# A change to a kernel

A Trainium2 kernel in raw Bass. Each change is traced through the code before it is run; then its result is given, and at the end why.

## The inputs

From the reference program:

~~~python
kernel_name = 'mk_lm_tower_d4_tok_ids512_r4_46eee4'
~~~

The reference program's inputs, by name, type and shape:

~~~text
x: int32 [2, 1024]
L0_tok_feature_table: float32 [121, 37]
L0_tok_special_embed: float32 [4, 128]
L0_tok_W1: float32 [37, 64]
L0_tok_b1: float32 [64]
L0_tok_W2: float32 [64, 128]
L0_tok_b2: float32 [128]
L0_attn_Wq: float32 [128, 128]
L0_attn_bq: float32 [128]
L0_attn_Wk: float32 [128, 128]
L0_attn_bk: float32 [128]
L0_attn_Wv: float32 [128, 128]
L0_attn_bv: float32 [128]
L0_ffn_fc1_w: float32 [512, 128]
L0_ffn_fc1_b: float32 [512]
L0_ffn_fc2_w: float32 [64, 512]
L0_ffn_fc2_b: float32 [64]
L1_attn_w_attn: float32 [128, 1544]
L1_attn_w_proj: float32 [512, 128]
L1_ffn_ln_g: float32 [128]
L1_ffn_ln_b: float32 [128]
L1_ffn_w_r: float32 [8, 128]
L1_ffn_b_r: float32 [8]
L1_ffn_W1: float32 [8, 128, 512]
L1_ffn_b1: float32 [8, 512]
L1_ffn_W2: float32 [8, 512, 128]
L1_ffn_b2: float32 [8, 128]
L2_attn_w_qkv: float32 [384, 128]
L2_attn_w_proj: float32 [128, 128]
L2_attn_b_proj: float32 [128]
L2_ffn_pos_w: float32 [128, 1, 3]
L2_ffn_pos_b: float32 [128]
L2_ffn_qkv_w: float32 [384, 128]
L2_ffn_qkv_b: float32 [384]
L2_ffn_wo_w: float32 [128, 128]
L2_ffn_wo_b: float32 [128]
L3_attn_Lambda_re: float32 [64]
L3_attn_Lambda_im: float32 [64]
L3_attn_B: float32 [64, 128, 2]
L3_attn_C: float32 [128, 64, 2]
L3_attn_D: float32 [128]
L3_attn_log_step: float32 [64]
L3_ffn_gate_w: float32 [128, 16]
L3_ffn_gate_b: float32 [16]
L3_ffn_shared_w1: float32 [128, 192]
L3_ffn_shared_b1: float32 [192]
L3_ffn_shared_w2: float32 [96, 128]
L3_ffn_shared_b2: float32 [128]
L3_ffn_shared_act: float32 [5]
L3_ffn_expert_w1: float32 [16, 128, 192]
L3_ffn_expert_b1: float32 [16, 192]
L3_ffn_expert_w2: float32 [16, 96, 128]
L3_ffn_expert_b2: float32 [16, 128]
L3_ffn_expert_act: float32 [16, 5]
~~~

## The kernel

This version passes the check below. Parts that the changes do not touch are left out, as marked.

~~~python
from contextlib import ExitStack
import numpy as np
import concourse.bass as bass
from concourse import mybir
F32 = mybir.dt.float32
I32 = mybir.dt.int32
ACT = mybir.ActivationFunctionType
ALU = mybir.AluOpType
AX = mybir.AxisListType
P = 128
D = 128
B = 2
S = 1024
N = B * S
TILES = N // P
CH = S // P
VOC = 121
EPS = 1e-5
BANK = 512
BIG = 1.0e30
FROM = 1
def signals(nc, m, prefix):
    def sem(name):
        m.signals.append(nc.alloc_semaphore(prefix + name))
        return m.signals[-1]
# ... lines 26 to 36 left out
RET_H, RET_D = 8, 64
CONST_COLS = {"ident": 128, "interp": 128, "pairmean": 128, "one": 128, "sel8": 8 * 128, "ropecos": S, "ropesin": S,
              "expand": 256, "pid": 1, "quarter": 4, "lower8": 64, "lower16": 256}
def constants():
    out = {}
    out["ident"] = np.eye(P, dtype=np.float32)
    half, pos = D // 2, np.linspace(0.0, 1.0, D, dtype=np.float32) * np.float32(D // 2 - 1)
# ... lines 44 to 69 left out
def layernorm(nc, m, name, src, dst, dstT, gain=None, shift=None):
    with ExitStack() as ctx:
# ... lines 72 to 74 left out
        sem = signals(nc, m, f"{name}_")
# ... lines 76 to 106 left out
        def _(pe):
            for t in range(TILES):
                pe.wait_ge(normed, t + 1)
                ins = pe.transpose(ps[:, t // 4, (t % 4) * P:(t % 4 + 1) * P], dst[:, t, :], m.ident)
# ... lines 111 to 113 left out
        def _(act):
            for g in range(TILES // 4):
# ... lines 116 to 121 left out
def load_stage(nc, m, w):
    with ExitStack() as ctx:
        def raw(name, shape, dt=F32):
            return ctx.enter_context(nc.sbuf_tensor(f"raw_{name}", shape, dt))
        sem = signals(nc, m, "")
# ... lines 127 to 137 left out
        sp_loads = [
            (m.consts[:, :], w["consts"]),
            (m.ids[:, :], w["x"].rearrange("(o b) n -> o (b n)", o=1).broadcast_to([P, N])),
# ... lines 141 to 182 left out
        def _(pe):
            pe.wait_ge(w_first, 16 * len(sp_loads))
            for i, (src, dst) in enumerate(jobs):
# ... lines 186 to 190 left out
                pe.transpose(ps[0:r, i % 8, 0:c], src, m.ident[0:c, 0:c]).then_inc(turned, 1)
def stage_l0_tables(nc, m, w):
    with ExitStack() as ctx:
        def sb(name, shape, dt=F32):
            return ctx.enter_context(nc.sbuf_tensor(f"l0_{name}", shape, dt))
        sem = signals(nc, m, "l0_")
# ... lines 197 to 209 left out
        ps_q = ctx.enter_context(nc.psum_tensor("l0_ps_q", [P, BANK], F32))
# ... lines 211 to 214 left out
        pe_step, act_step, dve_step, pool_step, special = (sem(x) for x in ("pe", "act", "dve", "pool", "special"))
        v_ones = sem("v_ones")
# ... lines 217 to 219 left out
        def _(pe):
            pe.transpose(ps_a[0:37, 0:VOC], m.feat[:, :], m.ident[0:VOC, 0:VOC]).then_inc(pe_step, 1)
# ... lines 222 to 228 left out
            pe.transpose(ps_e[:, 0:VOC], emb_n[:, :], m.ident[0:VOC, 0:VOC]).then_inc(pe_step, 1)
# ... lines 230 to 240 left out
            for b in range(B):
                pe.wait_ge(act_step, 8 + b)
                pe.transpose(ps_f[0:VOC, b * VOC:(b + 1) * VOC], prob[:, b, :], m.ident[0:VOC, 0:VOC]).then_inc(pe_step, 1)
# ... lines 244 to 290 left out
        def _(dve):
            steps = [0]
            def link(ins):
                steps[0] += 1
                ins.then_inc(dve_step, 1)
                dve.wait_ge(dve_step, steps[0])
# ... lines 297 to 314 left out
            for b in range(B):
                ins = dve.tensor_scalar(diag[:, b, :], m.ident[0:VOC, 0:VOC], absent[:, b:b + 1], None, ALU.mult)
# ... lines 317 to 320 left out
            dve.memset(v[:, D:D + 1], 1.0).then_inc(v_ones, 1)
            link(dve.tensor_copy(v[:, 0:D], ps_v[0:VOC, 0:D]))
            dve.wait_ge(v_ones, 1)
# ... lines 324 to 336 left out
def stage_l0_ffn(nc, m, w):
    NP = N // 2
    with ExitStack() as ctx:
        def sb(name, shape, dt=F32):
            return ctx.enter_context(nc.sbuf_tensor(f"l0f_{name}", shape, dt))
        sem = signals(nc, m, "l0f_")
# ... lines 343 to 355 left out
        def _(pe):
# ... lines 357 to 377 left out
            for t in range(TILES):
# ... lines 379 to 398 left out
        def _(dve):
# ... lines 400 to 407 left out
            for g in range(TILES // 4):
                dve.wait_ge(out_ready, g + 1)
                dve.tensor_copy(m.h[:, 4 * g:4 * g + 4, :], ps_o[:, g % 2, :].rearrange("p (t d) -> p t d", t=4)).then_inc(out_done, 1)
GATE_BIAS = 6.906768
HD = RET_H * RET_D
WIDE_PER_HEAD = 9
def stage_l1_attn(nc, m, w):
    layernorm(nc, m, "ln_l1a", m.h, m.xn, m.xnT)
    with ExitStack() as ctx:
# ... lines 417 to 423 stand in the diff
        r.keyfade = sb("keyfade", [P, B, CH, CH, RET_H])
        r.v = sb("v", [P, TILES, RET_H, RET_D + 1])
        r.wswap = sb("wswap", [P, 2 * HD])
        l1_gates(nc, m, r)
        l1_heads(nc, m, r)
def l1_gates(nc, m, r):
    with ExitStack() as ctx:
# ... lines 431 to 437 stand in the diff
        ps_l = ctx.enter_context(nc.psum_tensor("l1g_ps_l", [P, 2, BANK], F32))
        gates_ready, dve_step, act_step, pe_step = sem("gates_ready"), sem("dve_step"), sem("act_step"), sem("pe_step")
        v_ready, v_done, v_ones = sem("v_ready"), sem("v_done"), sem("v_ones")
        swapped = sem("swapped")
        block = ctx.enter_context(nc.Block())
# ... lines 443 to 467 stand in the diff
            pool.tensor_scalar(swap[:, :, 0], pairs[:, :, 1], -1.0, None, ALU.mult).then_inc(swapped, 1)
            pool.tensor_copy(swap[:, :, 1], pairs[:, :, 0]).then_inc(swapped, 1)
        @block.scalar
        def _(act):
            act.wait_ge(dve_step, 2)
            act.activation(u[:, :], w1[:, :], ACT.Exp, scale=-1.0).then_inc(act_step, 1)
            act.wait_ge(dve_step, 3)
            act.activation(lw[:, :], w1[:, :], ACT.Ln).then_inc(act_step, 1)
            for t in range(TILES):
                act.wait_ge(v_ready, t + 1)
                act.activation(r.v[:, t, :, 0:RET_D], ps_v[:, t % 2, :].rearrange("p (h d) -> p h d", h=RET_H), ACT.Copy)\
# ... lines 479 to 482 left out
            kf = r.keyfade[:, :, :, :, :].rearrange("p b j i h -> p (b j i h)")
            act.activation(kf, kf, ACT.Exp, scale=0.5).then_inc(act_step, 1)
        @block.vector
        def _(dve):
            steps = [0]
            def link(ins):
                steps[0] += 1
# ... lines 490 to 496 stand in the diff
            dve.wait_ge(act_step, 2)
            link(dve.tensor_scalar(w1[:, :], w1[:, :], -1.0, 1e-30, ALU.add, ALU.max))
            link(dve.reciprocal(w1[:, :], w1[:, :]))
# ... lines 500 to 508 stand in the diff
            dve.wait_ge(pe_step, 2)
            link(dve.tensor_copy(r.Lfirst[:, :, :].rearrange("p t h -> p (t h)"), ps_l[:, 1, 0:TILES * RET_H]))
            link(dve.tensor_tensor(gap[:, :, :], r.Lcol[:, :, :], r.Lfirst[:, :, :], ALU.subtract))
            for b in range(B):
                tiles = slice(b * CH, (b + 1) * CH)
                for j in range(CH):
                    ins = dve.tensor_tensor(r.keyfade[:, b, j, :, :], r.Lfirst[:, tiles, :],
# ... lines 516 to 519 left out
            dve.wait_ge(act_step, 4)
            link(dve.tensor_scalar(kf, kf, float(RET_D) ** -0.5, None, ALU.mult))
def l1_heads(nc, m, r):
    WIDE = WIDE_PER_HEAD * RET_H + CH // 2
    YJOBS = 4 * RET_H + CH // 2
    ROPES = 16
    OFF = [sum(CH - 1 - k for k in range(j)) * P for j in range(CH)]
    with ExitStack() as ctx:
# ... lines 528 to 534 stand in the diff
        decay = sb("decay", [P, 2, S])
        ty = sb("ty", [P, 2, RET_D + 1])
# ... lines 537 to 552 stand in the diff
            for h in range(RET_H):
                yield "scores", h
                if h % 2 == 1 and h < RET_H - 1:
                    yield "rope", h // 2 + 1
                if h >= 1:
                    yield "values", h - 1
            yield "values", RET_H - 1
# ... lines 560 to 565 stand in the diff
                def rope(hp):
                    for n in range(4):
                        job, kind, half = 4 * hp + n, n // 2, n % 2
                        cols = slice(kind * HD + hp * P, kind * HD + (hp + 1) * P)
                        x = m.xnT[:, bass.ds(b * S + half * BANK, BANK)]
                        pe.wait_ge(a_used, FROM + b * ROPES + job)
                        pe.matmul(ab[:, 0, :], m.w_attn[:, cols], x, start=True, stop=True).then_inc(a_filled, 1)
                        pe.wait_ge(b_used, FROM + b * ROPES + job)
# ... lines 574 to 589 stand in the diff
                    for i in range(CH):
                        t = slice(i * P, (i + 1) * P)
                        ins = pe.matmul(wide[:, slot, t], k[:, t], q[:, t], start=True, stop=True)
                    ins.then_inc(wide_filled, 1)
                    for j in range(CH - 1):
                        job += 1
                        slot = job % 2
                        pe.wait_ge(wide_free[slot], FROM + b * (WIDE // 2) + job // 2)
                        width = (CH - 1 - j) * P
                        for c in range(0, width, BANK):
                            n = min(BANK, width - c)
                            t0 = (j + 1) * P + c
                            ins = pe.matmul(wide[:, slot, c:c + n], k[:, j * P:(j + 1) * P], q[:, t0:t0 + n], start=True, stop=True)
                        ins.then_inc(wide_filled, 1)
                def values(h):
                    pe.wait_ge(diag_ready, FROM + b * RET_H + h + 1)
                    pe.wait_ge(off_squared, b * 7 * RET_H + 7 * (h + 1))
                    for g in range(4):
                        y = yps[:, (4 * h + g) % 2, :]
                        pe.wait_ge(y_used, FROM + b * YJOBS + max(4 * h + g - 1, 0))
# ... lines 610 to 620 left out
                for g in range(CH // 2):
                    job = WIDE_PER_HEAD * RET_H + g
                    slot = job % 2
                    pe.wait_ge(norm_step, b * 3 + 3)
                    pe.wait_ge(wide_free[slot], FROM + b * (WIDE // 2) + job // 2)
                    for e in range(2):
                        for c in range(4):
                            ins = pe.transpose(wide[:, slot, e * BANK + c * P:e * BANK + (c + 1) * P],
                                               yn[:, 2 * g + e, c * P:(c + 1) * P], m.ident)
                    ins.then_inc(wide_filled, 1)
                    pe.wait_ge(yT_ready, b * 4 + g + 1)
                    yjob = 4 * RET_H + g
                    pe.wait_ge(y_used, FROM + b * YJOBS + yjob - 1)
                    for e in range(2):
                        for c in range(4):
                            ins = pe.matmul(yps[:, yjob % 2, e * P:(e + 1) * P], yT[:, g % 2, e, c * P:(c + 1) * P],
                                            m.w_proj1[:, c, :], start=(c == 0), stop=(c == 3))
# ... lines 638 to 655 stand in the diff
                    dve.wait_ge(diag_ready, FROM + b * RET_H + max(h - 1, 0))
                    dve.tensor_tensor(decay[:, h % 2, :].rearrange("p (i t) -> p i t", i=CH),
                                      wide[:, job % 2, :].rearrange("p (i t) -> p i t", i=CH),
                                      r.Lcol[:, bass.ds(b * CH, CH), h].unsqueeze(2).broadcast_to([P, CH, P]),
                                      ALU.subtract).then_inc(gap_ready, 1)
                    dve.wait_ge(gap_ready, b * RET_H + h + 1)
                    dve.sem_inc(wide_free[job % 2], 1)
                    dve.wait_ge(y_filled, FROM + b * YJOBS + 4 * max(h - 1, 0))
                    for j in range(CH - 1):
                        job = WIDE_PER_HEAD * h + 2 + j
                        width = (CH - 1 - j) * P
                        dve.wait_ge(wide_filled, FROM + b * WIDE + job + 1)
                        dve.tensor_tensor(sq[:, h % 2, OFF[j]:OFF[j] + width].rearrange("p (i t) -> p i t", t=P),
                                          wide[:, job % 2, 0:width].rearrange("p (i t) -> p i t", t=P),
# ... lines 670 to 672 left out
                        dve.sem_inc(wide_free[job % 2], 1)
                    dve.wait_ge(diag_squared, b * RET_H + h + 1)
                    dve.wait_ge(decay_ready, b * RET_H + h + 1)
                    dve.tensor_tensor(sqd[:, h % 2, :], sqd[:, h % 2, :], decay[:, h % 2, :], ALU.mult).then_inc(diag_ready, 1)
                def values(h):
                    for g in range(4):
# ... lines 679 to 682 left out
                        if g == 0:
                            dve.tensor_tensor(ty[:, 1:2, :], y[:, 1:2, 0, :], fade[:, 1:2].unsqueeze(2).broadcast_to([P, 1, RET_D + 1]),
# ... lines 685 to 687 left out
                            dve.tensor_tensor(out[:, 1:2, :], ty[:, 1:2, :], y[:, 1:2, 1, :], ALU.add).then_inc(y_used, 1)
                        else:
                            dve.tensor_tensor(ty[:, :, :], y[:, :, 0, :], fade.unsqueeze(2).broadcast_to([P, 2, RET_D + 1]),
                                              ALU.mult).then_inc(ty_ready, 1)
                            dve.wait_ge(ty_ready, b * 4 * RET_H + 4 * h + g + 1)
                            dve.tensor_tensor(out, ty[:, :, :], y[:, :, 1, :], ALU.add).then_inc(y_used, 1)
                        dve.wait_ge(y_used, FROM + b * YJOBS + 4 * h + g + 1)
                for what, k in order():
                    {"rope": rope, "scores": scores, "values": values}[what](k)
                dve.tensor_scalar(rden[:, :, :], yraw[:, :, :, RET_D], 1e-6, None, ALU.max).then_inc(norm_step, 1)
                dve.wait_ge(norm_step, b * 3 + 1)
                dve.reciprocal(rden[:, :, :], rden[:, :, :]).then_inc(norm_step, 1)
                dve.wait_ge(norm_step, b * 3 + 2)
                for i in range(CH):
                    ins = dve.tensor_tensor(yn[:, i, :].rearrange("p (h d) -> p h d", h=RET_H), yraw[:, i, :, 0:RET_D],
                                            rden[:, i, :].unsqueeze(2).broadcast_to([P, RET_H, RET_D]), ALU.mult)
                ins.then_inc(norm_step, 1)
                for g in range(CH // 2):
# ... lines 706 to 708 left out
                    dve.tensor_tensor(hh, hh, yps[:, yjob % 2, 0:2 * P].rearrange("p (e d) -> p e d", e=2), ALU.add).then_inc(y_used, 1)
        @block.scalar
        def _(act):
            with act.Fori(0, B) as b:
                def scores(h):
                    act.wait_ge(gap_ready, b * RET_H + h + 1)
                    act.activation(decay[:, h % 2, :], decay[:, h % 2, :], ACT.Exp).then_inc(exp_ready, 1)
                    job = WIDE_PER_HEAD * h + 1
                    act.wait_ge(wide_filled, FROM + b * WIDE + job + 1)
                    act.wait_ge(y_filled, FROM + b * YJOBS + 4 * max(h - 1, 0))
                    act.activation(sqd[:, h % 2, :], wide[:, job % 2, :], ACT.Square, scale=float(RET_D) ** -0.5).then_inc(diag_squared, 1)
                    act.wait_ge(diag_squared, b * RET_H + h + 1)
                    act.sem_inc(wide_free[job % 2], 1)
# ... lines 722 to 727 left out
                        scores(k)
                for g in range(CH // 2):
                    job = WIDE_PER_HEAD * RET_H + g
                    act.wait_ge(wide_filled, FROM + b * WIDE + job + 1)
                    act.wait_ge(y_filled, FROM + b * YJOBS + 4 * RET_H + max(g - 1, 0))
                    act.activation(yT[:, g % 2, :, :].rearrange("p e n -> p (e n)"), wide[:, job % 2, :], ACT.Copy).then_inc(yT_ready, 1)
                    act.wait_ge(yT_ready, b * 4 + g + 1)
# ... lines 735 to 750 stand in the diff
                    g = decay[:, h % 2, :].rearrange("p (i t) -> p i t", i=CH)
                    pool.affine_select(out=g, in_=g, compare_op=ALU.is_ge, fill=0.0, base=0, pattern=[[0, CH], [1, P]],
                                       channel_multiplier=-1).then_inc(decay_ready, 1)
                for what, k in order():
                    if what != "values":
                        {"rope": rope, "scores": scores}[what](k)
def router(nc, m, r, name, E, wrT, lower, extra):
    G = E + extra
    with ExitStack() as ctx:
        def sb(x, shape, dt=F32):
            return ctx.enter_context(nc.sbuf_tensor(f"{name}_{x}", shape, dt))
        sem = signals(nc, m, f"{name}_")
        lg, gt, ge = sb("lg", [P, TILES, E]), sb("gt", [P, TILES, E, E]), sb("ge", [P, TILES, E, E])
        rank, mx = sb("rank", [P, TILES, E]), sb("mx", [P, TILES])
        gT, b2 = sb("gT", [G, N]), sb("b2", [G, D])
        ps_l = ctx.enter_context(nc.psum_tensor(f"{name}_ps_l", [P, BANK], F32))
        ps_g = ctx.enter_context(nc.psum_tensor(f"{name}_ps_g", [P, 4, BANK], F32))
        ps_b = ctx.enter_context(nc.psum_tensor(f"{name}_ps_b", [P, 2, BANK], F32))
        logits, exps, dve_step, turned, copied, biased, bias_used, b2_in = (
            sem(k) for k in ("logits", "exps", "dve_step", "turned", "copied", "biased", "bias_used", "b2_in"))
# ... lines 771 to 777 left out
        def _(pe):
            pe.wait_ge(r.s_router, r.n_router)
            for t in range(TILES):
                out = ps_l[:, t * E:(t + 1) * E]
# ... lines 782 to 785 left out
            for t in range(TILES):
                ins = pe.transpose(ps_g[0:G, t // 4, (t % 4) * P:(t % 4 + 1) * P], r.gates[:, t, :], m.ident)
# ... lines 788 to 790 left out
            for t in range(TILES):
# ... lines 792 to 799 left out
        def _(act):
            act.wait_ge(dve_step, 4)
            act.activation(r.gates[:, :, 0:E], lg[:, :, :], ACT.Exp).then_inc(exps, 1)
            for g in range(4):
                act.wait_ge(turned, g + 1)
                act.activation(gT[:, g * BANK:(g + 1) * BANK], ps_g[0:G, g, :], ACT.Copy).then_inc(copied, 1)
        @block.vector
        def _(dve):
            steps = [0]
            def link(ins):
                steps[0] += 1
                ins.then_inc(dve_step, 1)
                dve.wait_ge(dve_step, steps[0])
            def others(x):
                return x.unsqueeze(2).broadcast_to([P, TILES, E, E])
            def own(x):
                return x.unsqueeze(3).broadcast_to([P, TILES, E, E])
            dve.wait_ge(logits, 1)
            link(dve.tensor_copy(lg[:, :, :].rearrange("p t e -> p (t e)"), ps_l[:, 0:TILES * E]))
            link(dve.tensor_tensor(gt[:, :, :, :], others(lg[:, :, :]), own(lg[:, :, :]), ALU.is_gt))
            link(dve.tensor_tensor(ge[:, :, :, :], others(lg[:, :, :]), own(lg[:, :, :]), ALU.is_ge))
            dve.tensor_reduce(mx[:, :], lg[:, :, :], AX.X, ALU.max).then_inc(exps, 1)
            dve.wait_ge(exps, 1)
            link(dve.tensor_tensor(lg[:, :, :], lg[:, :, :], mx[:, :].unsqueeze(2).broadcast_to([P, TILES, E]), ALU.subtract))
            low = lower.bitcast(I32).unsqueeze(1).broadcast_to([P, TILES, E * E])
# ... lines 825 to 831 left out
            link(dve.tensor_tensor(r.gates[:, :, 0:E], r.gates[:, :, 0:E], mx[:, :].unsqueeze(2).broadcast_to([P, TILES, E]), ALU.mult))
# ... lines 833 to 840 left out
def l1_experts(nc, m, r):
    E, UNITS = 8, 8
    with ExitStack() as ctx:
        def sb(name, shape, dt=F32):
            return ctx.enter_context(nc.sbuf_tensor(f"l1e_{name}", shape, dt))
        sem = signals(nc, m, "l1e_")
        w1, w2, b1 = sb("w1", [P, 2, 512]), sb("w2", [P, 2, 4, D]), sb("b1", [P, 2, 4])
# ... lines 848 to 855 left out
        def _(sp):
            with sp.Fori(0, E // 2) as it:
                for k in range(2):
                    e = it * 2 + k
                    sp.wait_ge(down_ready, FROM + it * UNITS)
                    sp.dma_start(w1[:, k, :], r.W1_dram[bass.ds(e, 1), :, :].rearrange("e p f -> p (e f)")).then_inc(slot_in[k], 16)
# ... lines 862 to 865 left out
        def _(pe):
            pe.sem_inc(down_ready, FROM)
            with pe.Fori(0, E // 2) as it:
                def up(u):
# ... lines 870 to 872 left out
                    for c in range(4):
                        pe.wait_ge(hid_ready, FROM + it * 32 + max(4 * u + c - 3, 0))
                        pe.matmul(ps_u[:, c, :], w1[:, k, c * P:(c + 1) * P], r.hT[:, g * BANK:(g + 1) * BANK], start=True,
# ... lines 876 to 891 left out
        def _(act):
            act.sem_inc(hid_ready, FROM)
# ... lines 894 to 901 left out
        def _(dve):
            dve.sem_inc(down_used, FROM)
# ... lines 904 to 913 left out
def stage_l1_ffn(nc, m, w):
    with ExitStack() as ctx:
        def sb(name, shape, dt=F32):
            return ctx.enter_context(nc.sbuf_tensor(f"l1f_{name}", shape, dt))
        r = Core()
        r.hn, r.hT = sb("hn", [P, TILES, D]), sb("hT", [P, N])
        r.gates = sb("gates", [P, TILES, 8])
# ... lines 921 to 941 left out
def stage_l2_attn(nc, m, w):
    H, HW, ROLL, WIN = 8, 16, 32, 64
    with ExitStack() as ctx:
        def sb(name, shape, dt=F32):
            return ctx.enter_context(nc.sbuf_tensor(f"l2_{name}", shape, dt))
        sem = signals(nc, m, "l2_")
# ... lines 948 to 955 left out
        layernorm(nc, m, "ln_l2a", m.h, m.xn, m.xnT)
        qkv = sb("qkv", [P, 4, 3 * D])
        qk = sb("qk", [P, 2, H, H, HW])
# ... lines 959 to 962 left out
        oT = sb("oT", [P, S])
        yT = sb("yT", [P, S + ROLL])
        prime = sb("prime", [P, 1])
        ps_q = ctx.enter_context(nc.psum_tensor("l2_ps_q", [P, 4, BANK], F32))
        ps_t = ctx.enter_context(nc.psum_tensor("l2_ps_t", [P, BANK], F32))
        ps_g = ps_q[:, :, 0:2 * P].rearrange("p q (a n) -> p q a n", a=2)
        ps_o = ctx.enter_context(nc.psum_tensor("l2_ps_o", [P, BANK], F32))
        qkv_ready, qkv_in, qk_ready = (sem(x) for x in ("qkv_ready", "qkv_in", "qk_ready"))
        dve_step, exps, o_ready, o_turned, oT_in, moved, yT_in, out_ready, out_used = (
            sem(x) for x in ("dve_step", "exps", "o_ready", "o_turned", "oT_in", "moved", "yT_in", "out_ready", "out_used"))
# ... lines 973 to 975 left out
        def _(pe):
            pe.wait_ge(const_in, 32)
            for signal in (moved, out_ready, o_turned):
                pe.sem_inc(signal, FROM)
            for b in range(B):
                for g in range(2 * b, 2 * b + 2):
# ... lines 982 to 984 left out
                    for t in range(4):
                        n = 4 * g + t
                        ins = pe.matmul(ps_q[:, t, 0:3 * D], m.xnT[:, n * P:(n + 1) * P], m.wqkv2[:, :, :].rearrange("p c d -> p (c d)"),
# ... lines 988 to 992 left out
                    for t in range(4):
                        ins = pe.transpose(ps_t[:, t * P:(t + 1) * P], o[:, t, :], m.ident)
# ... lines 995 to 997 left out
                for h in range(H):
                    q = 32 * (h // 2)
                    for l in range(8):
                        ins = pe.matmul(ps_g[:, h // 2, h % 2, :], move[q:q + 32, h % 2, l, :], oT[q:q + 32, l:S:8], start=(l == 0), stop=(l == 7))
                ins.then_inc(moved, 1)
                pe.wait_ge(yT_in, b + 1)
                for g in range(2 * b, 2 * b + 2):
                    if g >= 1:
                        pe.wait_ge(out_used, g)
                    for t in range(4):
                        n = (4 * g + t) % CH
                        pe.matmul(ps_o[:, t * P:(t + 1) * P], yT[:, n * P:(n + 1) * P], m.wproj2[:, :], start=True, stop=False)
# ... lines 1010 to 1012 left out
        def _(act):
            act.activation(prime[:, :], m.pid, ACT.Exp, scale=-1.0)
            with act.Fori(0, B) as b:
                for half in range(2):
                    g = b * 2 + half
# ... lines 1018 to 1024 left out
                    if half == 0:
                        act.activation(oT[:, S - ROLL:S], ps_t[:, 0:ROLL], ACT.Copy)
                        act.activation(oT[:, 0:BANK - ROLL], ps_t[:, ROLL:BANK], ACT.Copy).then_inc(oT_in, 1)
                    else:
                        act.activation(oT[:, BANK - ROLL:S - ROLL], ps_t[:, :], ACT.Copy).then_inc(oT_in, 1)
                act.wait_ge(moved, FROM + b + 1)
                act.wait_ge(out_ready, FROM + b * 2)
                of = ps_g.rearrange("p q a (k r) -> p q a k r", r=8)
                to = yT[:, ROLL:ROLL + S].rearrange("p (k h r) -> p k h r", h=H, r=8)
                for h in range(H):
                    act.activation(to[:, 0:15, h, :], of[:, h // 2, h % 2, 0:15, :], ACT.Copy)
                for half in range(2):
                    place = (to[:, 15, 0:4, :] if half == 0 else yT[:, 0:ROLL].rearrange("p (h r) -> p h r", r=8))
                    ins = act.activation(place.rearrange("p (q a) r -> p q a r", a=2), of[:, 2 * half:2 * half + 2, :, 15, :], ACT.Copy)
                ins.then_inc(yT_in, 1)
        @block.gpsimd
        def _(pool):
            with pool.Fori(0, 2 * B) as g:
                pool.wait_ge(qkv_in, g + 1)
                for t in range(4):
# ... lines 1045 to 1047 left out
                    pool.tensor_tensor(qk[:, t % 2, :, :, :], q, k, ALU.mult).then_inc(qk_ready, 1)
        @block.vector
        def _(dve):
            for signal in (o_ready, dve_step):
                dve.sem_inc(signal, FROM)
            with dve.Fori(0, B) as b:
                for half in range(2):
                    g = b * 2 + half
                    steps = [0]
                    def link(ins):
                        steps[0] += 1
                        ins.then_inc(dve_step, 1)
                        dve.wait_ge(dve_step, FROM + g * STEPS + steps[0])
                    for t in range(4):
                        dve.wait_ge(qk_ready, g * 4 + t + 1)
                        link(dve.tensor_reduce(s[:, t, :, :].rearrange("p h g -> p (h g)"), qk[:, t % 2, :, :, :].rearrange("p h g d -> p (h g) d"), AX.X, ALU.add))
# ... lines 1064 to 1078 left out
                    dve.sem_inc(o_ready, 1)
# ... lines 1080 to 1089 left out
        def sb(name, shape, dt=F32):
            return ctx.enter_context(nc.sbuf_tensor(f"t_{name}", shape, dt))
# ... lines 1092 to 1099 left out
def topk_prepare(nc, m, r, w):
    with ExitStack() as ctx:
        def sb(name, shape, dt=F32):
            return ctx.enter_context(nc.sbuf_tensor(f"tp_{name}", shape, dt))
        sem = signals(nc, m, "tp_")
# ... lines 1105 to 1108 left out
        loaded, dve_step, pool_step, v_ready, v_done, b_ready = (
            sem(x) for x in ("loaded", "dve_step", "pool_step", "v_ready", "v_done", "b_ready"))
# ... lines 1111 to 1119 left out
        def _(pool):
# ... lines 1121 to 1125 left out
            for kind in range(2):
                pool.tensor_copy(r.wpad[:, kind, :, :].rearrange("p g (h x) -> p (g h) x", x=32)[:, :, 0:TW],
                                 m.wqkv3[:, kind, :].rearrange("p (gh d) -> p gh d", d=TW)).then_inc(pool_step, 1)
                pool.tensor_copy(brow[:, kind, :, :].rearrange("p g (h x) -> p (g h) x", x=32)[:, :, 0:TW],
                                 qkvb[:, kind * D:(kind + 1) * D].rearrange("p (gh d) -> p gh d", d=TW)).then_inc(pool_step, 1)
# ... lines 1131 to 1150 left out
            def link(ins):
                steps[0] += 1
                ins.then_inc(dve_step, 1)
                dve.wait_ge(dve_step, steps[0])
# ... lines 1155 to 1164 left out
def topk_attend(nc, m, r):
# ... lines 1166 to 1169 left out
    with ExitStack() as ctx:
        def sb(name, shape, dt=F32):
            return ctx.enter_context(nc.sbuf_tensor(f"ta_{name}", shape, dt))
        sem = signals(nc, m, "ta_")
# ... lines 1174 to 1176 left out
        top, ntop = sb("top", [P, 2, 2, 8]), sb("ntop", [P, 4])
# ... lines 1178 to 1210 left out
        def _(pe):
            with pe.Fori(0, B) as b:
# ... lines 1213 to 1222 left out
                def step(item0, tile0, query0, i, last):
# ... lines 1224 to 1233 left out
                    if i >= TH and h == 4:
                        tile = tile0 + (i // TH - 1)
                        pe.wait_ge(o_ready, tile + 1)
                        pe.transpose(ps_p[:, 0:P], o[:, :], m.ident).then_inc(o_turned, 1)
# ... lines 1238 to 1258 left out
                for n in range(8):
                    kind, grp, half = n // 4, (n // 2) % 2, n % 2
# ... lines 1261 to 1269 left out
        def _(act):
# ... lines 1271 to 1293 left out
            act.sem_inc(proj_done, 1)
            act.sem_inc(s_free, 2)
            act.sem_inc(acc_out, 1)
            with act.Fori(0, B) as b:
                for n in range(8):
                    kind, grp, half = n // 4, (n // 2) % 2, n % 2
                    act.wait_ge(proj_ready, b * 8 + n + 1)
                    act.nop(nofuse=True)
                    to = (qT, kT)[kind]
                    act.activation(to[:, grp, half * BANK:(half + 1) * BANK], ps_p[:, :], ACT.Identity,
                                   bias=r.bpad[:, kind, grp:grp + 1]).then_inc(proj_done, 1)
# ... lines 1305 to 1312 left out
        def _(pool):
# ... lines 1314 to 1326 left out
            pool.sem_inc(kept, KEPT)
# ... lines 1328 to 1333 left out
        def _(dve):
            def first_max(item0, i):
                dve.wait_ge(s_ready, item0 + (i + 1))
                dve.nop(nofuse=True)
                dve.max(top[:, i % 2, 0, :], ps_s[:, i % 2, :]).then_inc(max_done[0], 1)
            def first_replace(item0, i):
# ... lines 1340 to 1343 left out
                dve.match_replace(left[:, i % 4, :], top[:, i % 2, 0, :], ps_s[:, i % 2, :], -BIG).then_inc(first_out, 1)
            def second_max(item0, i):
                dve.wait_ge(first_out, item0 + (i + 1))
                dve.nop(nofuse=True)
                dve.max(top[:, i % 2, 1, :], left[:, i % 4, :]).then_inc(max_done[1], 1)
            def second_replace(item0, i):
                dve.wait_ge(max_done[1], item0 + (i + 1))
                dve.nop(nofuse=True)
                dve.match_replace(left[:, i % 4, :], top[:, i % 2, 1, :], left[:, i % 4, :], -BIG).then_inc(left_ready, 1)
# ... lines 1353 to 1376 left out
            dve.sem_inc(out_used, 1)
# ... lines 1378 to 1385 left out
        def sb(name, shape, dt=F32):
            return ctx.enter_context(nc.sbuf_tensor(f"l3_{name}", shape, dt))
# ... lines 1388 to 1390 left out
        r.w1, r.w2, r.v1, r.v2, r.dd = (sb(x, [P, P]) for x in ("w1", "w2", "v1", "v2", "dd"))
# ... lines 1392 to 1407 left out
def ssm_prepare(nc, m, r, ST):
    with ExitStack() as ctx:
        def sb(name, shape, dt=F32):
            return ctx.enter_context(nc.sbuf_tensor(f"l3p_{name}", shape, dt))
# ... lines 1412 to 1421 left out
        sem = signals(nc, m, "l3p_")
        dve_step, act_step, outs, turned, x_ready = (sem(k) for k in ("dve_step", "act_step", "outs", "turned", "x_ready"))
# ... lines 1424 to 1429 left out
        def _(act):
# ... lines 1431 to 1436 left out
            act.activation(v["sh"], v["half"], ACT.Sin).then_inc(act_step, 1)
# ... lines 1438 to 1444 left out
        def _(pool):
# ... lines 1446 to 1450 left out
            pool.tensor_scalar(r.dd[:, :], m.ident, r.D[:, 0:1], None, ALU.mult).then_inc(x_ready, 1)
        @block.tensor
        def _(pe):
# ... lines 1454 to 1458 left out
            pe.transpose(ps_b[:, ST:P], bbar[:, 1, :], m.ident[0:ST, 0:ST]).then_inc(turned, 1)
# ... lines 1460 to 1462 left out
            def link(ins):
                steps[0] += 1
                ins.then_inc(dve_step, 1)
                dve.wait_ge(dve_step, steps[0])
# ... lines 1467 to 1474 left out
            link(dve.tensor_scalar(v["half"], v["r"], 0.5, None, ALU.mult))
# ... lines 1476 to 1508 left out
def ssm_run(nc, m, r):
    JOBS = N // BANK
    with ExitStack() as ctx:
        def sb(name, shape, dt=F32):
            return ctx.enter_context(nc.sbuf_tensor(f"l3r_{name}", shape, dt))
        sem = signals(nc, m, "l3r_")
# ... lines 1515 to 1523 left out
        def _(pe):
            def drive(j):
# ... lines 1526 to 1528 left out
                pe.matmul(ps_2[:, j % 2, :], r.w2[:, :], m.xnT[:, j * BANK:(j + 1) * BANK], start=True, stop=True).then_inc(bu_ready, 1)
# ... lines 1530 to 1579 left out
        def sb(name, shape, dt=F32):
            return ctx.enter_context(nc.sbuf_tensor(f"l3f_{name}", shape, dt))
# ... lines 1582 to 1588 left out
        sem = signals(nc, m, "l3f_")
# ... lines 1590 to 1610 left out
        sem = signals(nc, m, "l3s_")
        turned, dve_step, act_step = (sem(x) for x in ("turned", "dve_step", "act_step"))
# ... lines 1613 to 1629 left out
            def link(ins):
                steps[0] += 1
                ins.then_inc(dve_step, 1)
                dve.wait_ge(dve_step, steps[0])
# ... lines 1634 to 1649 left out
def l3_experts(nc, m, r, w):
# ... lines 1651 to 1653 left out
    with ExitStack() as ctx:
        def sb(name, shape, dt=F32):
            return ctx.enter_context(nc.sbuf_tensor(f"l3e_{name}", shape, dt))
        sem = signals(nc, m, "l3e_")
        w1, w2 = sb("w1", [P, 2, 2 * L3_I]), sb("w2", [L3_I, 2, D])
# ... lines 1659 to 1661 left out
        ps_g = ctx.enter_context(nc.psum_tensor("l3e_ps_g", [P, 2, BANK], F32))
# ... lines 1663 to 1671 left out
        def _(sp):
            def load(k, w1_src, w2_src, units):
                sp.wait_ge(u_ready, FROM + units)
                sp.dma_start(w1[:, k, :], w1_src).then_inc(w1_in[k], 16)
# ... lines 1676 to 1687 left out
        def _(pe):
            def up(it, u):
# ... lines 1690 to 1694 left out
                pe.matmul(ps_g[0:L3_I, u % 2, :], w1[:, k, 0::2], r.hT[:, g * BANK:(g + 1) * BANK], start=True, stop=True).then_inc(g_ready, 1)
                if not (isinstance(n, int) and n < 2):
                    pe.wait_ge(u_out, n - 1)
                pe.matmul(ps_u[0:L3_I, u % 2, :], w1[:, k, 1::2], r.hT[:, g * BANK:(g + 1) * BANK], start=True, stop=True).then_inc(u_ready, 1)
# ... lines 1699 to 1707 left out
            for signal in (u_ready, down_ready):
                pe.sem_inc(signal, FROM)
# ... lines 1710 to 1754 left out
        def _(dve):
# ... lines 1756 to 1778 left out
            dve.sem_inc(down_free, 2)
# ... lines 1780 to 1795 left out
    def sb(name, shape, dt=F32):
        return ctx.enter_context(nc.sbuf_tensor(name, shape, dt))
    m.consts = sb("consts", [P, sum(CONST_COLS.values())])
    at, part = 0, {}
# ... lines 1800 to 1802 left out
    m.ident, m.interp, m.pairmean, m.one, m.sel8 = (part[x] for x in ("ident", "interp", "pairmean", "one", "sel8"))
    m.ropecos, m.ropesin, m.expand, m.pid = (part[x] for x in ("ropecos", "ropesin", "expand", "pid"))
    m.quarter, m.lower8, m.lower16 = part["quarter"], part["lower8"], part["lower16"]
    m.h, m.xn, m.xnT = sb("h", [P, TILES, D]), sb("xn", [P, TILES, D]), sb("xnT", [P, N])
# ... lines 1807 to 1811 left out
    m.w_attn, m.w_proj1 = sb("w_attn", [P, 3 * HD + RET_H]), sb("w_proj1", [P, 4, D])
# ... lines 1813 to 1815 left out
    def sb(name, shape, dt=F32):
        return ctx.enter_context(nc.sbuf_tensor(name, shape, dt))
# ... lines 1818 to 1863 left out
~~~

## The check

Each version is built for the chip and then run in the instruction-level simulator with its race detector on. The run must end, and the outputs must be finite and agree with the reference within bounds. A version can fail by a data race, a semaphore race, a deadlock, NaN or inf, wrong values, a read of memory that it has not written, or a refusal by the build. The simulator fills memory that was never written with NaN and refuses most reads of bytes that still belong to an earlier tile. The race detector takes semaphore waits and drains, with what follows from them, as order. Queue order serves between TensorE's matmuls and transposes, except in the row-tile case below; on another engine it does not order a compute instruction's write after an earlier compute instruction's read, whatever the distance. It also counts as data races, when nothing orders them, two engines on one PSUM bank and 32-partition quadrant, reads included; two matmuls from different row tiles of one tiling mode into one bank and quadrant; and two Pool instructions in which different Q7 cores both read or both write the same 16 partitions, the cores being counted from each operand's start partition. A wait on an engine's compute instruction covers its earlier compute instructions. Most reads of SBUF or PSUM bytes last written under another tensor's name are refused, padding included.

## Change 1, to the kernel above

~~~diff
--- before.py
+++ after.py
@@ -417,7 +417,7 @@
         def sb(name, shape, dt=F32):
             return ctx.enter_context(nc.sbuf_tensor(f"l1_{name}", shape, dt))
         r = Core()
-        r.LT = sb("LT", [RET_H, N])
+        r.LT = sb("LT", [P, N])
         r.Lcol = sb("Lcol", [P, TILES, RET_H])
         r.Lfirst = sb("Lfirst", [P, TILES, RET_H])
         r.fade = sb("fade", [P, TILES, RET_H])
@@ -431,7 +431,7 @@
         def sb(name, shape, dt=F32):
             return ctx.enter_context(nc.sbuf_tensor(f"l1g_{name}", shape, dt))
         sem = signals(nc, m, "l1g_")
-        x, u, w1, lw = sb("x", [RET_H, N]), sb("u", [RET_H, N]), sb("w1", [RET_H, N]), sb("lw", [RET_H, N])
+        x, u, w1, lw = (sb(k, [P, TILES * RET_H]) for k in ("x", "u", "w1", "lw"))
         gap = sb("gap", [P, TILES, RET_H])
         ps_g = ctx.enter_context(nc.psum_tensor("l1g_ps_g", [P, 4, BANK], F32))
         ps_v = ctx.enter_context(nc.psum_tensor("l1g_ps_v", [P, 2, BANK], F32))
@@ -443,25 +443,30 @@
         @block.tensor
         def _(pe):
             pe.wait_ge(m.s_wattn, 16)
-            for g in range(4):
-                ins = pe.matmul(ps_g[0:RET_H, g, :], m.w_attn[:, 3 * HD:3 * HD + RET_H], m.xnT[:, g * BANK:(g + 1) * BANK],
-                                start=True, stop=True)
+            for t in range(TILES):
+                ins = pe.matmul(ps_l[:, 1, t * RET_H:(t + 1) * RET_H], m.xnT[:, t * P:(t + 1) * P],
+                                m.w_attn[:, 3 * HD:3 * HD + RET_H], start=True, stop=True)
             ins.then_inc(gates_ready, 1)
             for t in range(TILES):
                 if t >= 2:
                     pe.wait_ge(v_done, t - 1)
                 pe.matmul(ps_v[:, t % 2, :], m.xnT[:, t * P:(t + 1) * P], m.w_attn[:, 2 * HD:3 * HD], start=True,
                           stop=True).then_inc(v_ready, 1)
+            pe.wait_ge(dve_step, 8)
+            for t in range(TILES):
+                ins = pe.transpose(ps_g[0:RET_H, t // 4, (t % 4) * P:(t % 4 + 1) * P], x[:, t * RET_H:(t + 1) * RET_H], m.ident)
+            ins.then_inc(gates_ready, 1)
             pe.wait_ge(dve_step, 9)
             for t in range(TILES):
-                ins = pe.transpose(ps_l[:, 0, t * RET_H:(t + 1) * RET_H], r.LT[:, t * P:(t + 1) * P], m.ident[0:RET_H, 0:RET_H])
+                ins = pe.transpose(ps_l[:, 0, t * RET_H:(t + 1) * RET_H], r.LT[0:RET_H, t * P:(t + 1) * P], m.ident[0:RET_H, 0:RET_H])
             ins.then_inc(pe_step, 1)
             pe.wait_ge(dve_step, 10)
             pe.matmul(ps_l[:, 1, 0:TILES * RET_H], m.one[0:1, :], r.Lcol[0:1, :, :].rearrange("p t h -> p (t h)"),
                       start=True, stop=True).then_inc(pe_step, 1)
         @block.gpsimd
         def _(pool):
-            pool.memset(r.v[:, :, :, RET_D:RET_D + 1], 1.0).then_inc(v_ones, 1)
+            pool.memset(r.v[:, :, :, RET_D:RET_D + 1], 1.0)
+            pool.memset(r.LT[:, :], 0.0).then_inc(v_ones, 1)
             pool.wait_ge(m.s_wattn, 16)
             pairs = m.w_attn[:, 0:2 * HD].rearrange("p (c two) -> p c two", two=2)
             swap = r.wswap[:, :].rearrange("p (c two) -> p c two", two=2)
@@ -490,7 +495,7 @@
                 ins.then_inc(dve_step, 1)
                 dve.wait_ge(dve_step, steps[0])
             dve.wait_ge(gates_ready, 1)
-            link(dve.tensor_scalar(x[:, :], ps_g[0:RET_H, :, :].rearrange("p g n -> p (g n)"), GATE_BIAS, None, ALU.add))
+            link(dve.tensor_scalar(x[:, :], ps_l[:, 1, 0:TILES * RET_H], GATE_BIAS, None, ALU.add))
             link(dve.scalar_tensor_tensor(w1[:, :], x[:, :], -1.0, x[:, :], ALU.mult, ALU.max))
             dve.wait_ge(act_step, 1)
             link(dve.tensor_scalar(w1[:, :], u[:, :], 1.0, None, ALU.add))
@@ -500,9 +505,12 @@
             link(dve.tensor_tensor(lw[:, :], lw[:, :], u[:, :], ALU.mult))
             link(dve.tensor_tensor(lw[:, :], lw[:, :], w1[:, :], ALU.mult))
             link(dve.scalar_tensor_tensor(x[:, :], x[:, :], 0.0, lw[:, :], ALU.min, ALU.subtract))
+            dve.wait_ge(v_ones, 1)
+            dve.wait_ge(gates_ready, 2)
             for b in range(B):
-                ins = dve.tensor_tensor_scan(r.LT[:, b * S:(b + 1) * S], x[:, b * S:(b + 1) * S], x[:, b * S:(b + 1) * S],
-                                             0.0, ALU.add, ALU.bypass)
+                lg = ps_g[0:RET_H, 2 * b:2 * b + 2, :].rearrange("p g n -> p (g n)")
+                to = r.LT[0:RET_H, b * S:(b + 1) * S]
+                ins = dve.tensor_tensor_scan(to, lg, to, 0.0, ALU.add, ALU.add)
             link(ins)
             dve.wait_ge(pe_step, 1)
             link(dve.tensor_copy(r.Lcol[:, :, :].rearrange("p t h -> p (t h)"), ps_l[:, 0, 0:TILES * RET_H]))
@@ -528,7 +536,8 @@
         def sb(name, shape, dt=F32):
             return ctx.enter_context(nc.sbuf_tensor(f"l1h_{name}", shape, dt))
         sem = signals(nc, m, "l1h_")
-        qk = sb("qk", [P, 2, 2, S])
+        qr = sb("qr", [P, 2, S])
+        kz = sb("kz", [P, 2, 2, S])
         rc, rs = sb("rc", [P, 2, BANK]), sb("rs", [P, 2, BANK])
         sq = sb("sq", [P, 2, 28 * P])
         sqd = sb("sqd", [P, 2, S])
@@ -537,16 +546,17 @@
         yraw = sb("yraw", [P, CH, RET_H, RET_D + 1])
         rden = sb("rden", [P, CH, RET_H])
         yn = sq[:, :, :].rearrange("p a n -> p (a n)")[:, 0:CH * HD].rearrange("p (i n) -> p i n", i=CH)
-        yT = sb("yT", [P, 2, 2, HD])
+        yT = decay[:, :, :].rearrange("p a (e n) -> p a e n", e=2)
         ab = ctx.enter_context(nc.psum_tensor("l1h_ab", [P, 2, BANK], F32))
         wide = ctx.enter_context(nc.psum_tensor("l1h_wide", [P, 2, 2 * BANK], F32))
         yps = ctx.enter_context(nc.psum_tensor("l1h_y", [P, 2, BANK], F32))
-        a_filled, b_filled, a_used, b_used, rope_ready = (sem(x) for x in ("a_filled", "b_filled", "a_used", "b_used", "rope_ready"))
+        a_filled, b_filled, a_used, b_used, q_ready, k_ready = (
+            sem(x) for x in ("a_filled", "b_filled", "a_used", "b_used", "q_ready", "k_ready"))
         wide_filled, wide_free = sem("wide_filled"), [sem("wide_free0"), sem("wide_free1")]
         scaled, off_squared = sem("scaled"), sem("off_squared")
         gap_ready, exp_ready, decay_ready, diag_squared, diag_ready = (sem(x) for x in ("gap_ready", "exp_ready", "decay_ready", "diag_squared", "diag_ready"))
         y_filled, y_used, ty_ready = sem("y_filled"), sem("y_used"), sem("ty_ready")
-        norm_step, yT_ready, yT_used = sem("norm_step"), sem("yT_ready"), sem("yT_used")
+        norm_step, yT_ready, yT_used, kz_clear = sem("norm_step"), sem("yT_ready"), sem("yT_used"), sem("kz_clear")
         block = ctx.enter_context(nc.Block())
         def order():
             yield "rope", 0
@@ -560,6 +570,7 @@
         @block.tensor
         def _(pe):
             pe.wait_ge(m.s_wproj1, 16)
+            pe.wait_ge(kz_clear, 1)
             for signal in (y_filled, wide_filled):
                 pe.sem_inc(signal, FROM)
             with pe.Fori(0, B) as b:
@@ -574,16 +585,17 @@
                         pe.matmul(ab[:, 1, :], r.wswap[:, cols], x, start=True, stop=True).then_inc(b_filled, 1)
                 def scores(h):
                     job = WIDE_PER_HEAD * h
-                    slot, top = job % 2, 64 * (h % 2)
+                    slot = job % 2
                     pe.wait_ge(wide_free[slot], FROM + b * (WIDE // 2) + job // 2)
                     pe.nop(nofuse=True)
                     for half in range(2):
-                        ins = pe.matmul(wide[:, slot, half * BANK:(half + 1) * BANK], m.sel8[0:8, h * P:(h + 1) * P],
+                        ins = pe.matmul(wide[:, slot, half * BANK:(half + 1) * BANK], m.sel8[:, h * P:(h + 1) * P],
                                         r.LT[:, bass.ds(b * S + half * BANK, BANK)], start=True, stop=True)
                     ins.then_inc(wide_filled, 1)
                     if h % 2 == 0:
-                        pe.wait_ge(rope_ready, FROM + b * ROPES + 4 * (h // 2 + 1))
-                    q, k = qk[top:top + 64, (h // 2) % 2, 0, :], qk[top:top + 64, (h // 2) % 2, 1, :]
+                        pe.wait_ge(q_ready, FROM + b * (ROPES // 2) + 2 * (h // 2 + 1))
+                        pe.wait_ge(k_ready, FROM + b * (ROPES // 2) + 2 * (h // 2 + 1))
+                    q, k = qr[:, (h // 2) % 2, :], kz[:, (h // 2) % 2, h % 2, :]
                     job += 1
                     slot = job % 2
                     pe.wait_ge(wide_free[slot], FROM + b * (WIDE // 2) + job // 2)
@@ -638,18 +650,29 @@
                     ins.then_inc(y_filled, 1)
         @block.vector
         def _(dve):
-            for signal in (a_used, b_used, *wide_free, y_used, diag_ready):
+            for signal in (a_used, b_used, k_ready, *wide_free, y_used, diag_ready):
                 dve.sem_inc(signal, FROM)
             with dve.Fori(0, B) as b:
                 def rope(hp):
                     for n in range(4):
                         job, half = 4 * hp + n, n % 2
                         t = slice(half * BANK, (half + 1) * BANK)
-                        dve.wait_ge(rope_ready, FROM + b * ROPES + max(job - 1, 0))
+                        if n < 2:
+                            dve.wait_ge(k_ready, FROM + b * (ROPES // 2) + max(2 * hp - 1 + n, 0))
+                        else:
+                            dve.wait_ge(q_ready, FROM + b * (ROPES // 2) + 2 * hp + n - 1)
                         dve.wait_ge(a_filled, b * ROPES + job + 1)
                         dve.tensor_tensor(rc[:, job % 2, :], ab[:, 0, :], m.ropecos[:, t], ALU.mult).then_inc(a_used, 1)
                         dve.wait_ge(b_filled, b * ROPES + job + 1)
                         dve.tensor_tensor(rs[:, job % 2, :], ab[:, 1, :], m.ropesin[:, t], ALU.mult).then_inc(b_used, 1)
+                        if n < 2:
+                            continue
+                        dve.wait_ge(b_used, FROM + b * ROPES + job + 1)
+                        dve.wait_ge(wide_filled, FROM + b * WIDE + WIDE_PER_HEAD * max(2 * hp - 2, 0))
+                        for k in range(2):
+                            c = slice(64 * k, 64 * k + 64)
+                            ins = dve.tensor_tensor(kz[c, hp % 2, k, t], rc[c, job % 2, :], rs[c, job % 2, :], ALU.add)
+                        ins.then_inc(k_ready, 1)
                 def scores(h):
                     job = WIDE_PER_HEAD * h
                     dve.wait_ge(wide_filled, FROM + b * WIDE + job + 1)
@@ -735,16 +758,19 @@
                     act.sem_inc(wide_free[job % 2], 1)
         @block.gpsimd
         def _(pool):
-            pool.sem_inc(rope_ready, FROM)
+            for k in range(2):
+                ins = pool.memset(kz[64 * (1 - k):64 * (2 - k), :, k, :], 0.0)
+            ins.then_inc(kz_clear, 1)
+            pool.sem_inc(q_ready, FROM)
             with pool.Fori(0, B) as b:
                 def rope(hp):
                     pool.wait_ge(wide_filled, FROM + b * WIDE + WIDE_PER_HEAD * max(2 * hp - 2, 0))
-                    for n in range(4):
-                        job, kind, half = 4 * hp + n, n // 2, n % 2
+                    for half in range(2):
+                        job = 4 * hp + half
                         pool.wait_ge(b_used, FROM + b * ROPES + job + 1)
                         pool.wait_ge(a_used, FROM + b * ROPES + job + 1)
-                        pool.tensor_tensor(qk[:, hp % 2, kind, half * BANK:(half + 1) * BANK], rc[:, job % 2, :], rs[:, job % 2, :],
-                                           ALU.add).then_inc(rope_ready, 1)
+                        pool.tensor_tensor(qr[:, hp % 2, half * BANK:(half + 1) * BANK], rc[:, job % 2, :], rs[:, job % 2, :],
+                                           ALU.add).then_inc(q_ready, 1)
                 def scores(h):
                     pool.wait_ge(exp_ready, b * RET_H + h + 1)
                     pool.nop(nofuse=True)
~~~

### Trace

1. The diff, hunk by hunk.
- `r.LT` goes from [8, N] to [P, N].
- `x, u, w1, lw` become [P, 128].
- Gate logits go to `ps_l` bank 1. Later `x` is transposed into `ps_g` on `dve_step` 8, with `gates_ready` 2.
- Pool memsets `r.LT`, and `v_ones` moves to that memset.
- The first DVE step reads `ps_l`. The scan reads `ps_g` and `r.LT` in place.
- `qk` is split into `qr` and `kz`, and `yT` becomes a view of `decay`. `rope_ready` is replaced by `q_ready` and `k_ready`; `kz_clear` is new.
- PE scores contract over 128 rows. DVE rope adds k into `kz`. Pool clears `kz` and adds only q.

2. Space. A [8, N] fp32 tensor already reserves 8 KiB on every partition, so `LT` does not grow, and the four gate tensors drop to 512 B each. In the heads, `qk` was 16 KiB; `kz` is 16 KiB and `qr` adds 8 KiB, while the old `yT` (2·2·512·4 = 8 KiB) goes. Growth is zero.

3. Gate matmul. Trip t=0 has stationary `xnT[:, 0:128]` and moving `w_attn[:, 3*HD:3*HD+8]`, giving [128 tokens, 8] into columns 0:8; t=15 gives 120:128. Each has `start=True`, so bits of the whole bank clear, but no group accumulates and data stays. DVE reads after `gates_ready` 1. PE next touches `ps_v`, which is another tensor. Bank 1 of `ps_l` is rewritten by the `m.one` matmul only after `dve_step` 10, so DVE's read at step 1 is over.

4. Step counts in `l1_gates`: 1 x, 2 |x|, 3 u+1, 4 and 5 on w1, 6 and 7 on lw, 8 the final x, 9 scan, 10 Lcol. These match the PE's waits of 8, 9 and 10. Could the PE's new wait on 8 lock? Before it stand the v matmuls, which need `v_done` from Act. Act reaches those after `dve_step` 3, and DVE step 3 needs only `act_step` 1. DVE reaches 8 without the second `gates_ready`, since that wait follows link 8. No cycle.

5. Transposes. `x[:, t*8:t*8+8]` is [128, 8] with the full ident, giving [8, 128] at `ps_g[0:8, t//4, ...]`. Row h, column t*128+p is token t*128+p, the layout that the scan needs. For b=1 the scan reads banks 2 and 3, which are contiguous.

6. Scan operands. `lg` in PSUM is the only PSUM tensor input, and `to` in SBUF is both the second input and the output. With add/add the state is state + lg + 0, provided that `to` holds zeros. Who writes them? `pool.memset(r.LT[:, :], 0.0).then_inc(v_ones, 1)`, with `dve.wait_ge(v_ones, 1)` before the scan. Each element is read before it is rewritten at the same place, and b=1 touches other columns. The earlier `r.v` memset lost its increment, but the wait on the later Pool instruction covers it. Both memsets start at partition 0, so the Q7 cores agree.

7. Scores' broadcast matmul now reads `m.sel8[:, ...]` over 128 rows and all of `r.LT`. Rows 8 to 127 of `LT` are the memset zeros. The `sel8` rows come with `(m.consts[:, :], w["consts"])`, a load of all partitions, so they are written; finite values times zero add nothing. The packing lines for `sel8` are left out.

8. `kz` zeros. k=0 clears rows 64:128, k=1 clears rows 0:64. DVE writes rows 0:64 for k=0 and 64:128 for k=1, so the halves are complementary and every read row is written. With q of both heads in `qr`, the zero half removes the other head. DVE's inputs `rc[c]` and `rs[c]` start in the same quadrant.

9. Do the Pool memsets collide between Q7 cores? The first starts at partition 64, so cores 0 to 3 write 64:128; the second has cores 0 to 3 on 0:64. These are disjoint. But the first `qr` add writes 64:128 with cores 4 to 7. The Trainium skill says, on the GPSIMD page, that consecutive Pool instructions are no barrier between cores, and by the check's rule for different Q7 cores writing the same 16 partitions, a wait or an explicit drain must order these two. Pool's rope(0) begins with `pool.wait_ge(wide_filled, FROM + ...)`. The first `wide_filled` increment is the PE's `sem_inc`, issued after `pe.wait_ge(kz_clear, 1)`. The chain memset, `kz_clear`, PE, `wide_filled`, Pool closes it. Against the previous block's Pool copies, the join at the block's end is not printed; before the change the heads' PE already reads `r.wswap` with no other wait in the printed lines.

10. `rc`/`rs` reuse. The slot is n%2.
- hp=0, b=0: n=0 and n=1 wait for `k_ready` 1, the initial increment. n=2 waits for `q_ready` 2 (Pool's half 0 done), n=3 for 3.
- hp=2: n=0 waits for 1+3, the k add of job 6, which used slot 0; n=1 waits for 1+4, job 7. n=2 waits for `q_ready` 1+5, n=3 for 1+6.
- b=1, hp=0: n=0 waits for 1+8, all k adds of the batch before.

The DVE add itself follows `b_used` ≥ FROM + job + 1, its own last product, which covers the `rc` product in front. `k_ready` sits on the second of two adds and covers both.

11. Overwriting `kz` and `qr`. Rope 2 reuses slot 0, read by heads 0 and 1: the wait is 1+18, and each head has 1+1+7 = 9 fills, so both are finished. Rope 3 waits for 1+36, through head 3. At b=1, rope 0 and 1 wait for 1+76, the whole former batch. The PE waits for `q_ready` and `k_ready` at 1+2 for head 0 and 1+8 for head 6, which are the totals after ropes 0 and 3.

12. Deadlock through the new DVE-to-Pool waits? DVE rope(1) n=2 needs Pool's rope(1), which follows Pool scores(1), which needs Act's exp of head 1, which needs `gap_ready` 2. DVE gave that in scores(1), before rope(1) in `order()`. Act's scores(0) needs fills the PE has issued, with `y_filled` at FROM, and what DVE signals in its scores(0), also before rope(1). Pool's `b_used` waits concern n=0 and n=1, which DVE finishes before n=2. `q_ready` is incremented only by Pool and `k_ready` only by DVE, so no wait can be met by a stranger. No cycle.

13. `yT` over `decay`. Act's first `yT` write follows `wide_filled` of the tail transposes, which follow `norm_step` 3 on DVE, later than every `decay` read there. Pool's select was awaited through `decay_ready`. For g=2, Act waits for `y_filled` 1+33, so the matmuls of g=0 have read the slot. In batch 1, DVE's gap write waits for a PE fill issued after the `yT` matmuls, and a wait on that covers them. The tensor name stays `l1h_decay`.

14. Weighing. No printed wait fails by count, no cycle forms, and every new operand has a writer ordered before it. The riskiest new access is the Pool memset at start partition 64 beside the 128-partition `qr` add, which `pe.wait_ge(kz_clear, 1)` ahead of the PE's `wide_filled` increment closes. Next is the `yT` alias, closed by the `norm_step` and `wide_filled` chain. Residual doubt lies in the unseen packing of `sel8` and the block join. The forecast is a pass.

Verdict before the run: it passes the check (chance of passing: 87 in 100).

### Result

The version passed the check.

## Why change 1 passed

A near version failed with a data race:

~~~text
RaceCondition: Serialization hazard (Pool instruction with Q7 core 4 reading SBUF partitions 64-79 then Pool instruction with Q7 core 0 reading SBUF partitions 64-79): the earlier instruction is Pool instruction #24 and engine Pool is only synchronized with Pool instructions through #23 when the current instruction issues; two Q7 cores both reading, or both writing, the same 16 SBUF partitions at the same time can corrupt data and hang the Pool engine (seen on trn2 hardware). Make the Pool engine wait for the earlier instruction's completion before it issues the current one.
Earlier instruction:
[cut]
~~~

From that version to this one (the hunks that bear on the fault; 3 others are left out):

~~~diff
--- before.py
+++ after.py
@@ -656,9 +658,20 @@
                         job, half = 4 * hp + n, n % 2
                         t = slice(half * BANK, (half + 1) * BANK)
-                        dve.wait_ge(rope_ready, FROM + b * ROPES + max(job - 1, 0))
+                        if n < 2:
+                            dve.wait_ge(k_ready, FROM + b * (ROPES // 2) + max(2 * hp - 1 + n, 0))
+                        else:
+                            dve.wait_ge(q_ready, FROM + b * (ROPES // 2) + 2 * hp + n - 1)
                         dve.wait_ge(a_filled, b * ROPES + job + 1)
                         dve.tensor_tensor(rc[:, job % 2, :], ab[:, 0, :], m.ropecos[:, t], ALU.mult).then_inc(a_used, 1)
                         dve.wait_ge(b_filled, b * ROPES + job + 1)
                         dve.tensor_tensor(rs[:, job % 2, :], ab[:, 1, :], m.ropesin[:, t], ALU.mult).then_inc(b_used, 1)
+                        if n < 2:
+                            continue
+                        dve.wait_ge(b_used, FROM + b * ROPES + job + 1)
+                        dve.wait_ge(wide_filled, FROM + b * WIDE + WIDE_PER_HEAD * max(2 * hp - 2, 0))
+                        for k in range(2):
+                            c = slice(64 * k, 64 * k + 64)
+                            ins = dve.tensor_tensor(kz[c, hp % 2, k, t], rc[c, job % 2, :], rs[c, job % 2, :], ALU.add)
+                        ins.then_inc(k_ready, 1)
                 def scores(h):
                     job = WIDE_PER_HEAD * h
@@ -749,20 +762,14 @@
                 ins = pool.memset(kz[64 * (1 - k):64 * (2 - k), :, k, :], 0.0)
             ins.then_inc(kz_clear, 1)
-            pool.sem_inc(rope_ready, FROM)
+            pool.sem_inc(q_ready, FROM)
             with pool.Fori(0, B) as b:
                 def rope(hp):
                     pool.wait_ge(wide_filled, FROM + b * WIDE + WIDE_PER_HEAD * max(2 * hp - 2, 0))
-                    for n in range(4):
-                        job, kind, half = 4 * hp + n, n // 2, n % 2
+                    for half in range(2):
+                        job = 4 * hp + half
                         pool.wait_ge(b_used, FROM + b * ROPES + job + 1)
                         pool.wait_ge(a_used, FROM + b * ROPES + job + 1)
-                        t = slice(half * BANK, (half + 1) * BANK)
-                        if kind == 0:
-                            pool.tensor_tensor(qr[:, hp % 2, t], rc[:, job % 2, :], rs[:, job % 2, :], ALU.add).then_inc(rope_ready, 1)
-                        else:
-                            for k in range(2):
-                                c = slice(64 * k, 64 * k + 64)
-                                ins = pool.tensor_tensor(kz[c, hp % 2, k, t], rc[c, job % 2, :], rs[c, job % 2, :], ALU.add)
-                            ins.then_inc(rope_ready, 1)
+                        pool.tensor_tensor(qr[:, hp % 2, half * BANK:(half + 1) * BANK], rc[:, job % 2, :], rs[:, job % 2, :],
+                                           ALU.add).then_inc(q_ready, 1)
                 def scores(h):
                     pool.wait_ge(exp_ready, b * RET_H + h + 1)
~~~

The easiest place to break is Pool work that starts at partition 64. The deciding rule is the check's and the message's: each operand's start partition sets the core numbering, and two Pool instructions in which different cores both read, or both write, the same 16 partitions need a completion wait or an explicit drain between them. The GPSIMD page supplies the reason: consecutive Pool instructions are no barrier between cores.

In the near version Pool also did the k adds. Its full-range `qr` add has core 4 read `rc` and `rs` on 64-79. The following `kz[c, hp % 2, k, t]` add with `c` = 64:128 has core 0 read them. The `b_used` wait for job 2 reached Pool through DVE's `rope_ready, FROM + b * ROPES + max(job - 1, 0)`, which covers only job 0's add, not job 1's. So #24 is likely job 1's `qr` add and the reader the k = 1 add of job 2; the message does not name the lines.

Here DVE does both half adds, ending in `ins.then_inc(k_ready, 1)`, and Pool's rope keeps only adds on `qr[:, ...]`, starting at 0.

The remaining start-64 Pool instruction is the `kz` memset. It is ordered before the first `qr` add by `kz_clear`, PE's `pe.wait_ge(kz_clear, 1)`, PE's `wide_filled` increment and Pool's wait on it.

The trace in hindsight. The forecast was right. Step 9 decided it: it applied the two-core rule to the memset at partition 64 and followed the `kz_clear` chain. Steps 10 to 12 closed the waits that came with moving the k adds to DVE. The trace never named that move as what keeps the core hazard out of rope.



Step 7 rested on the left-out packing of `sel8`, and step 9 on the unprinted block join; the pass shows both held in the simulator, and settles nothing about the chip.

To carry over. When a Pool add is split into partition halves, count the Q7 cores from each operand's start partition and ask whether the waits in front cover the immediately preceding full-range Pool instruction, not just an earlier one.
